# A change to a kernel

A Trainium2 kernel in raw Bass. Each change is traced through the code before it is run; then its result is given, and at the end why.

## The inputs

The reference program's inputs, by name, type and shape:

~~~text
x: float32 [16, 128, 256]
ctx_1024: float32 [16, 128, 256]
L0_xattn_Wq: float32 [256, 256]
L0_xattn_bq: float32 [256]
L0_xattn_Wk: float32 [256, 256]
L0_xattn_bk: float32 [256]
L0_xattn_Wv: float32 [256, 256]
L0_xattn_bv: float32 [256]
L0_xattn_Wo: float32 [256, 256]
L0_xattn_bo: float32 [256]
L0_ffn_wr: float32 [256, 8]
L0_ffn_br: float32 [8]
L0_ffn_w1: float32 [8, 256, 1024]
L0_ffn_b1: float32 [8, 1024]
L0_ffn_w2: float32 [8, 1024, 256]
L0_ffn_b2: float32 [8, 256]
~~~

## The kernel

This version passes the check below. Parts that the changes do not touch are left out, as marked.

~~~python
from contextlib import ExitStack
import concourse.bass as bass
from concourse import mybir
ALU = mybir.AluOpType
ACT = mybir.ActivationFunctionType
AX_X = mybir.AxisListType.X
F32 = mybir.dt.float32
F16 = mybir.dt.float16
I32 = mybir.dt.int32
class Batch:
    def __init__(self, half, parity):
        self.half, self.p, self.n = half, parity, half * 2 + parity
def cross_attention_moe_kernel(nc, x, ctxT, wqT, bqT, wkT, bkT, wvT, bv, woT, bo, wr, br, w1, b1T, w2, b2, out):
    NB, S, D = x.shape
    P = 128
    KC = D // P
    HEADS = 16
    HD = D // HEADS
    HG = P // HD
    QUAD = 4
    NQ = HEADS // QUAD
    E, _, F = w1.shape
    FC = F // P
    NTOK = NB * S
    TILES = NTOK // P
    SLOTS = (NTOK + E * (P - 1)) // P
    SLOTS_W = SLOTS + SLOTS % 2
    EPS = 1e-5
    SCALE = float(HD) ** -0.5
    NEWTON_STEPS = 3
    NEWTON_OPS = 3 + 3 * NEWTON_STEPS
    RSQRT_MAGIC = 0x5F3759DF
    OUT_OF_BOUNDS = 2 * NTOK
    SCAN = (NB - 1).bit_length()
    assert S == P and D == KC * P and E * TILES == P
    with ExitStack() as ctx:
        def sb(name, shape, dt=F32):
            return ctx.enter_context(nc.sbuf_tensor(name, shape, dt))
        def psum(name, shape, dt=F32):
            return ctx.enter_context(nc.psum_tensor(name, shape, dt))
        def sem(name):
            return ctx.enter_context(nc.semaphore(name))
# ... lines 43 to 47 left out
        wv_sb = sb("wv_sb", [P, KC, D])
        wo_sb = sb("wo_sb", [P, KC, D])
        wr_sb = sb("wr_sb", [P, KC, E])
        bq_sb = sb("bq_sb", [P, KC])
        bk_sb = sb("bk_sb", [P, KC])
# ... lines 53 to 55 left out
        ident = sb("ident", [P, P])
        before = sb("before", [P, P], F16)
# ... lines 58 to 66 left out
        x_sb = sb("x_sb", [P, 2, D])
        xb_sb = sb("xb_sb", [P, 2, D])
        ctx_sb = sb("ctx_sb", [P, 2, KC, P])
        xn = sb("xn", [P, D])
        xnT = sb("xnT", [P, KC, P])
        qT = sb("qT", [P, KC, P])
        kT = sb("kT", [P, KC, P])
        k_diag = sb("k_diag", [P, KC, HG, P])
        v_diag = sb("v_diag", [P, 2, KC, HG, P])
        probs = sb("probs", [P, HEADS, P])
        probsT = sb("probsT", [P, 2, QUAD * P])
# ... lines 78 to 83 left out
        oT = sb("oT", [P, 2, KC, P])
        record = sb("record", [P, 2, 2 * D])
# ... lines 86 to 104 left out
        PAD = E
# ... lines 106 to 129 left out
        h_sb = probsT[:].rearrange("p b k -> p (b k)")
        y_sb = record[:, 0].rearrange("p (b d) -> p b d", b=2)
        x1_b2 = record[:, 1].rearrange("p (b d) -> p b d", b=2)
        b2_sb = k_diag[:].rearrange("p c h s -> p (c h s)")[:, 0:E * D]
        banks = [psum(f"bank{i}", [P, 512]) for i in range(8)]
        S_BANK, O_BANK, T_BANK = banks[0:3], banks[3], banks[4:6]
        Y_BANK = banks[2:4]
        BANK_A, BANK_B = banks[6], banks[7]
        records = nc.dram_tensor("records", [NTOK, 2 * D], F32).ap()
        names = """consts_pool consts_dve wq_in wk_in wv_in wo_in wr_in bias_in w1_in w2_in b2_in
            xb_done k_ready k_taken v_ready v_taken xT_ready xT_taken q_ready q_taken
            stats1 aggr1 stats2 aggr2 newton xn_done xn2_done scores_ready max_done neg_done exp_done
            probsT_ready probsT_taken values_weighed recip_done recip_d_done rT_ready rT_taken oT_done
            y_ready x1_done x2T_ready x2T_taken logits_ready logits_taken
# ... lines 144 to 147 left out
        sm = {n: sem(n) for n in names}
        x_in = [sem("x_in0"), sem("x_in1")]
        ctx_in = [sem("ctx_in0"), sem("ctx_in1")]
        kdiag_in = [sem("kdiag_in0"), sem("kdiag_in1")]
        record_out = [sem("record_out0"), sem("record_out1")]
        gathered_in = [sem("gathered_in0"), sem("gathered_in1")]
        y_out = [sem("y_out0"), sem("y_out1")]
        KDIAG_DMAS = HG
        def held(eng, value):
            return value if isinstance(value, int) else eng.to_reg(value)
        def steps(eng, first, step, last):
            first()
            step(Batch(0, 0), Batch(0, 1), Batch(1, 0), None)
            with eng.Fori(0, NB // 2 - 2) as j:
                step(Batch(j, 1), Batch(j + 1, 0), Batch(j + 1, 1), Batch(j, 0))
                step(Batch(j + 1, 0), Batch(j + 1, 1), Batch(j + 2, 0), Batch(j, 1))
            h = NB // 2 - 1
            step(Batch(h - 1, 1), Batch(h, 0), Batch(h, 1), Batch(h - 1, 0))
            step(Batch(h, 0), Batch(h, 1), None, Batch(h - 1, 1))
            step(Batch(h, 1), None, None, Batch(h, 0))
            last(Batch(h, 1))
        def slots(eng, body):
            assert SLOTS % 2 == 1
            body(0, 0, 0)
            with eng.Fori(0, SLOTS // 2) as j:
                body(j * 2 + 1, 1, j)
                body(j * 2 + 2, 0, j + 1)
        block = ctx.enter_context(nc.Block())
        @block.sync
        def _(sp):
            def load(b):
                sp.dma_start(ctx_sb[:, b.p], ctxT[bass.ds(b.n, 1)].rearrange("o (c p) s -> p (o c) s", p=P)).then_inc(ctx_in[b.p], 16)
                sp.dma_start(x_sb[:, b.p], x[bass.ds(b.n, 1)].rearrange("o p d -> p (o d)")).then_inc(x_in[b.p], 16)
            def k_blocks(b):
                taken, scored = held(sp, b.n + 1), held(sp, b.n * NQ)
                sp.wait_ge(sm["consts_pool"], 3)
                sp.wait_ge(sm["k_taken"], taken)
                if not (isinstance(b.n, int) and b.n == 0):
                    sp.wait_ge(sm["scores_ready"], scored)
                for h in range(HG):
                    rows = slice(HD * h, HD * (h + 1))
                    sp.dma_start(k_diag[rows, :, h, :], kT[rows]).then_inc(kdiag_in[b.p], 16)
            def save_record(b):
                sp.wait_ge(sm["xn2_done"], b.n + 1)
                sp.dma_start(records[bass.ds(b.n * P, P), :], record[:, b.p]).then_inc(record_out[b.p], 16)
            def first():
                for b, names in ((Batch(0, 0), (("wk_in", wk_sb, wkT), ("wv_in", wv_sb, wvT), ("wq_in", wq_sb, wqT))),
                                 (Batch(0, 1), (("wo_in", wo_sb, woT),))):
                    load(b)
                    for name, dst, src in names:
                        sp.dma_start(dst[:], src.rearrange("(c p) n -> p c n", p=P)).then_inc(sm[name], 16)
                sp.dma_start(wr_sb[:], wr.rearrange("(c p) e -> p c e", p=P)).then_inc(sm["wr_in"], 16)
                k_blocks(Batch(0, 0))
            def step(b, nxt, after, prev):
                if after is not None:
                    sp.wait_ge(sm["v_ready"], b.n + 1)
                    sp.wait_ge(sm["xn_done"], b.n + 1)
                    sp.wait_ge(sm["xb_done"], b.n + 1)
                    load(after)
                if nxt is not None:
                    k_blocks(nxt)
                if prev is not None:
                    save_record(prev)
            def last(b):
                save_record(b)
                sp.dma_start(b2_sb, b2.rearrange("(o n) -> o n", o=1).broadcast_to([P, E * D])).then_inc(sm["b2_in"], 16)
            steps(sp, first, step, last)
        @block.gpsimd
        def _(pool):
            g = nc.gpsimd
            g.memset(k_diag[:], 0.0)
            g.memset(v_diag[:], 0.0)
            g.memset(ident[:], 0.0)
            g.memset(before[:], 1.0)
            g.memset(ends[:], 0.0)
            g.memset(seen[:], 0.0).then_inc(sm["consts_pool"], 1)
            pool.wait_ge(sm["consts_pool"], 1)
            g.affine_select(out=ident[:], in_=ident[:], compare_op=ALU.not_equal, fill=1.0, base=0,
                            pattern=[[-1, P]], channel_multiplier=1)
# ... lines 227 to 232 left out
            g.iota(tok_i[:], pattern=[[P, NB]], base=1, channel_multiplier=1)
            g.iota(slot_i[:], pattern=[[1, SLOTS_W]], base=0, channel_multiplier=0).then_inc(sm["consts_pool"], 1)
            pool.wait_ge(sm["consts_pool"], 2)
            g.tensor_copy(iota_row[:], iota_i[:])
            g.tensor_copy(iota_part[:], iota_part_i[:])
            g.tensor_copy(rev[:], rev_i[:])
            g.tensor_copy(tok1[:], tok_i[:])
            g.tensor_copy(slot_f[:], slot_i[:]).then_inc(sm["consts_pool"], 1)
            def add_bo(b, used):
                pool.wait_ge(x_in[b.p], (b.half + 1) * 16)
                if used is not None:
                    pool.wait_ge(sm["x1_done"], used.n + 1)
                g.tensor_tensor(xb_sb[:, b.p], x_sb[:, b.p], bo_sb[:], ALU.add).then_inc(sm["xb_done"], 1)
            pool.wait_ge(sm["bias_in"], 16 * 6)
            add_bo(Batch(0, 0), None)
            add_bo(Batch(0, 1), None)
            with pool.Fori(0, NB // 2 - 1) as j:
                add_bo(Batch(j + 1, 0), Batch(j, 0))
                add_bo(Batch(j + 1, 1), Batch(j, 1))
            def scatter(s, p, j):
                if not (isinstance(j, int) and j == 0):
                    pool.wait_ge(y_out[p], j * 16)
                g.tensor_copy(s_idx[:, p], scatter_i[:, bass.ds(s, 1)]).then_inc(sm["scattered"], 1)
                count = held(pool, s + 1)
                pool.wait_ge(sm["index_done"], 2)
                pool.wait_ge(sm["scattered"], count)
                pool.wait_ge(sm["ye_done"], count)
                g.indirect_dma_start(out=out[:, :], out_offset=bass.IndirectOffsetOnAxis(ap=s_idx[:, p], axis=0),
                                     in_=y_sb[:, p], in_offset=None, bounds_check=NTOK - 1, oob_is_err=False)\
                    .then_inc(y_out[p], 16)
            def gather(s, p, wait_used=True):
                if wait_used:
                    pool.wait_ge(sm["b2_done"], s - 1)
                    pool.wait_ge(sm["xeT_taken"], s - 1)
                g.tensor_copy(g_idx[:, p], gather_i[:, bass.ds(s, 1)]).then_inc(sm["idx_copied"], 1)
                copied = held(pool, s + 1)
# ... lines 269 to 295 left out
        def _(act):
            a = nc.scalar
            def rep(v, n):
                return v.rearrange("(o n) -> o n", o=1).broadcast_to([P, n])
# ... lines 300 to 303 left out
            act.dma_start(br_sb[:], rep(br, E)).then_inc(sm["bias_in"], 16)
            act.dma_start(b1_sb[:], b1T).then_inc(sm["bias_in"], 16)
            def load_expert(b):
                e = bass.ds(b.half, 1)
                if b.p == 0:
                    act.dma_start(w1_sb[:, e].rearrange("p o c f -> p (o c) f"),
                                  w1[e].rearrange("o (c p) f -> p (o c) f", p=P)).then_inc(sm["w1_in"], 16)
                else:
                    act.dma_start(w2_sb[:, e].rearrange("p o c d -> p (o c) d"),
                                  w2[e].rearrange("o (c p) d -> p (o c) d", p=P)).then_inc(sm["w2_in"], 16)
            def exps(b, q):
                act.wait_ge(sm["neg_done"], b.n * NQ + (q + 1))
                for i in range(QUAD):
                    h = QUAD * q + i
                    ins = a.activation(probs[:, h], S_BANK[q % 3][:, P * i:P * (i + 1)], ACT.Exp, scale=SCALE,
                                       bias=neg_max[:, h:h + 1], accum_out=sums[:, b.p, h:h + 1])
                ins.then_inc(sm["exp_done"], 1)
            def take_k(b, prev):
                act.wait_ge(sm["k_ready"], b.n + 1)
                if prev is not None:
                    act.wait_ge(kdiag_in[prev.p], (prev.half + 1) * (16 * KDIAG_DMAS))
                for c in range(KC):
                    ins = a.activation(kT[:, c], BANK_B[:, P * c:P * (c + 1)], ACT.Identity,
                                       bias=bk_sb[:, c:c + 1])
                ins.then_inc(sm["k_taken"], 1)
            def take_xT(b):
                act.wait_ge(sm["xT_ready"], b.n + 1)
                a.copy(xnT[:], BANK_A[:, 0:D].rearrange("p (c s) -> p c s", c=KC)).then_inc(sm["xT_taken"], 1)
            def take_q(b):
                act.wait_ge(sm["q_ready"], b.n + 1)
                for c in range(KC):
                    ins = a.activation(qT[:, c], BANK_A[:, P * c:P * (c + 1)], ACT.Identity,
                                       bias=bq_sb[:, c:c + 1])
                ins.then_inc(sm["q_taken"], 1)
            def take_x2T(b):
                act.wait_ge(sm["x2T_ready"], b.n + 1)
                a.copy(x2T[:], BANK_B[:, 0:D].rearrange("p (c s) -> p c s", c=KC)).then_inc(sm["x2T_taken"], 1)
            def take_probsT(b, q):
                act.wait_ge(sm["probsT_ready"], b.n * NQ + (q + 1))
                if q >= 2:
                    act.wait_ge(sm["values_weighed"], b.n * NQ + (q - 1))
                elif not (isinstance(b.n, int) and b.n == 0):
                    act.wait_ge(sm["values_weighed"], b.n * NQ + (q - 1))
                a.copy(probsT[:, q % 2], T_BANK[q % 2][:]).then_inc(sm["probsT_taken"], 1)
            def take_rT(b):
                act.wait_ge(sm["rT_ready"], b.n + 1)
                a.copy(recipsT[:], O_BANK[:, D:2 * D].rearrange("p (c s) -> p c s", c=KC)).then_inc(sm["rT_taken"], 1)
            def first():
                act.wait_ge(sm["bias_in"], 16 * 6)
                take_k(Batch(0, 0), None)
                take_xT(Batch(0, 0))
                take_q(Batch(0, 0))
            def step(b, nxt, after, prev):
                load_expert(b)
                for q in range(NQ - 1):
                    exps(b, q)
                if nxt is not None:
                    take_k(nxt, b)
                take_probsT(b, 0)
                if nxt is not None:
                    take_xT(nxt)
                exps(b, NQ - 1)
                take_probsT(b, 1)
                if nxt is not None:
                    take_q(nxt)
                take_probsT(b, 2)
                if prev is not None:
                    take_x2T(prev)
                take_probsT(b, 3)
                take_rT(b)
            def last(b):
                take_x2T(b)
            steps(act, first, step, last)
            with nc.scalar.register("slot_expert_act") as reg:
                def expert_gelu(s, p, j):
                    a.reg_load(reg, slot_e_i[0:1, bass.ds(s, 1)])
                    e = nc.s_assert_within(a.snap(reg), 0, E - 1)
                    for c in range(FC):
                        if c % 4 == 0:
                            act.wait_ge(sm["hT_ready"], s * 2 + (c // 4 + 1))
                        ins = a.activation(hT[:, c], T_BANK[c // 4][:, P * (c % 4):P * (c % 4 + 1)], ACT.Gelu,
                                           bias=b1_sb[:, bass.ds(e * FC + c, 1)])
# ... lines 386 to 390 left out
        def _(dve):
            v = nc.vector
            LN2, LN1 = 0, 1
            def stats_of(src, col, name, count):
                count = held(dve, count)
                v.bn_stats(stats[:, col], src).then_inc(sm["stats" + name], 1)
                dve.wait_ge(sm["consts_dve"], 1)
                dve.wait_ge(sm["stats" + name], count)
                v.bn_aggr(mean_var[:, col], stats[:, col]).then_inc(sm["aggr" + name], 1)
            def stats_x(b):
                dve.wait_ge(x_in[b.p], (b.half + 1) * 16)
                if not isinstance(b.n, int) or b.n > 0:
                    dve.wait_ge(sm["xn_done"], b.n)
                stats_of(x_sb[:, b.p], LN1, "1", b.n + 1)
            def inverse_roots(turn):
                n = [0]
                def link(ins):
                    n[0] += 1
                    ins.then_inc(sm["newton"], 1)
                    dve.wait_ge(sm["newton"], turn * NEWTON_OPS + n[0])
                link(v.tensor_scalar(nw_v[:], mean_var[:, :, 1], EPS, None, ALU.add))
                link(v.tensor_scalar(nw_i[:], nw_v[:].bitcast(I32), 1, None, ALU.logical_shift_right))
                link(v.tensor_scalar(nw_y[:].bitcast(I32), nw_i[:], -1, RSQRT_MAGIC, ALU.mult, ALU.add))
                for _ in range(NEWTON_STEPS):
                    link(v.tensor_tensor(nw_t[:], nw_y[:], nw_y[:], ALU.mult))
                    link(v.scalar_tensor_tensor(out=nw_u[:], in0=nw_t[:], scalar=-0.5, in1=nw_v[:],
                                                op0=ALU.mult, op1=ALU.mult))
                    link(v.scalar_tensor_tensor(out=nw_y[:], in0=nw_u[:], scalar=1.5, in1=nw_y[:],
                                                op0=ALU.add, op1=ALU.mult))
            def normalize(dst, src, col, done):
                v.tensor_scalar(dst, src, mean_var[:, col, 0:1], nw_y[:, col:col + 1],
                                ALU.subtract, ALU.mult).then_inc(done, 1)
            def maxima(b, q):
                dve.wait_ge(sm["scores_ready"], b.n * NQ + (q + 1))
                hs = slice(QUAD * q, QUAD * (q + 1))
                v.tensor_reduce(row_max[:, hs], S_BANK[q % 3][:].rearrange("p (h k) -> p h k", k=P), AX_X,
                                ALU.max).then_inc(sm["max_done"], 1)
                dve.wait_ge(sm["max_done"], b.n * NQ + (q + 1))
                v.tensor_scalar(neg_max[:, hs], row_max[:, hs], -SCALE, None, ALU.mult).then_inc(sm["neg_done"], 1)
            def residual(b):
                dve.wait_ge(sm["y_ready"], b.n + 1)
                dve.wait_ge(sm["xb_done"], b.n + 1)
                if not isinstance(b.n, int) or b.n >= 2:
                    if isinstance(b.n, int):
                        dve.wait_ge(record_out[b.p], b.half * 16)
                    else:
                        dve.wait_ge(record_out[b.p], b.half * 16)
                v.tensor_tensor(record[:, b.p, 0:D], BANK_A[:, 0:D], xb_sb[:, b.p], ALU.add)\
                    .then_inc(sm["x1_done"], 1)
                dve.wait_ge(sm["x1_done"], b.n + 1)
                stats_of(record[:, b.p, 0:D], LN2, "2", b.n + 1)
            def take_v(b):
                dve.wait_ge(sm["v_ready"], b.n + 1)
                for c in range(KC):
                    blocks = v_diag[:, b.p, c].rearrange("p h (i d) -> p (h i) d", d=HD)[:, ::HG + 1, :]
                    ins = v.tensor_tensor(blocks, BANK_B[:, P * c:P * (c + 1)].rearrange("p (h d) -> p h d", d=HD),
                                          bv_sb[:, P * c:P * (c + 1)].rearrange("p (h d) -> p h d", d=HD), ALU.add)
                ins.then_inc(sm["v_taken"], 1)
            def take_logits(b):
                dve.wait_ge(sm["logits_ready"], b.n + 1)
                v.tensor_tensor(logits[:, bass.ds(b.n, 1)].rearrange("p o e -> p (o e)"), BANK_A[:, 0:E], br_sb[:],
                                ALU.add).then_inc(sm["logits_taken"], 1)
            def reciprocals(b):
                dve.wait_ge(sm["exp_done"], (b.n + 1) * NQ)
                v.reciprocal(recips[:], sums[:, b.p]).then_inc(sm["recip_done"], 1)
                dve.wait_ge(sm["recip_done"], b.n + 1)
                v.tensor_copy(recips_d[:], recips[:].unsqueeze(2).broadcast_to([P, HEADS, HD]))\
                    .then_inc(sm["recip_d_done"], 1)
            def normalize_heads(b):
                dve.wait_ge(sm["rT_taken"], b.n + 1)
                dve.wait_ge(sm["values_weighed"], (b.n + 1) * NQ)
                v.tensor_tensor(oT[:, b.p], O_BANK[:, 0:D].rearrange("p (c s) -> p c s", c=KC), recipsT[:],
                                ALU.mult).then_inc(sm["oT_done"], 1)
            def first():
                v.memset(mean_var[:], 1.0).then_inc(sm["consts_dve"], 1)
                dve.wait_ge(sm["consts_dve"], 1)
                dve.wait_ge(sm["consts_pool"], 3)
                dve.wait_ge(sm["bias_in"], 16 * 6)
                b = Batch(0, 0)
                stats_x(b)
                dve.wait_ge(sm["aggr1"], 1)
                inverse_roots(0)
                normalize(xn[:], x_sb[:, 0], LN1, sm["xn_done"])
                take_v(b)
                stats_x(Batch(0, 1))
                dve.wait_ge(sm["aggr1"], 2)
                inverse_roots(1)
            def step(b, nxt, after, prev):
                if nxt is not None:
                    dve.wait_ge(sm["xT_ready"], b.n + 1)
                    normalize(xn[:], x_sb[:, nxt.p], LN1, sm["xn_done"])
                for q in range(NQ - 1):
                    maxima(b, q)
                if prev is not None:
                    residual(prev)
                maxima(b, NQ - 1)
                if after is not None:
                    stats_x(after)
                    dve.wait_ge(sm["aggr1"], after.n + 1)
                if prev is not None:
                    dve.wait_ge(sm["aggr2"], prev.n + 1)
                inverse_roots(b.n + 2)
                if nxt is not None:
                    take_v(nxt)
                if prev is not None:
                    normalize(record[:, prev.p, D:2 * D], record[:, prev.p, 0:D], LN2, sm["xn2_done"])
                reciprocals(b)
                if prev is not None:
                    take_logits(prev)
                normalize_heads(b)
            def last(b):
                residual(b)
                dve.wait_ge(sm["aggr2"], b.n + 1)
                inverse_roots(b.n + 3)
                normalize(record[:, b.p, D:2 * D], record[:, b.p, 0:D], LN2, sm["xn2_done"])
                take_logits(b)
            steps(dve, first, step, last)
            n = [0]
            def link(ins):
                n[0] += 1
                ins.then_inc(sm["table"], 1)
                dve.wait_ge(sm["table"], n[0])
# ... lines 513 to 573 left out
                def take_xe(s, p):
                    dve.wait_ge(sm["xeT_ready"], s + 1)
                    v.tensor_copy(xeT[:, p], BANK_A[:, 0:D].rearrange("p (c s) -> p c s", c=KC))\
                        .then_inc(sm["xeT_taken"], 1)
                def take_h(s):
                    for c in range(2):
                        dve.wait_ge(sm["h_ready"], s * 2 + (c + 1))
                        v.tensor_copy(h_sb[:, 512 * c:512 * (c + 1)], S_BANK[c][:]).then_inc(sm["h_taken"], 1)
                def add_b2(s, p, j):
                    v.reg_load(reg, slot_e_i[0:1, bass.ds(s, 1)])
                    e = nc.s_assert_within(v.snap(reg), 0, E - 1)
                    dve.wait_ge(gathered_in[p], (j + 1) * 16)
                    v.tensor_tensor(x1_b2[:, p], gathered[:, p, 0:D], b2_sb[:, bass.ds(e * D, D)], ALU.add)\
                        .then_inc(sm["b2_done"], 1)
                def finish(s, p, j):
                    dve.wait_ge(sm["b2_done"], s + 1)
                    dve.wait_ge(sm["ye_ready"], s + 1)
                    if not (isinstance(j, int) and j == 0):
                        dve.wait_ge(y_out[p], j * 16)
                    v.tensor_tensor(y_sb[:, p], x1_b2[:, p], Y_BANK[p][:, 0:D], ALU.add)\
                        .then_inc(sm["ye_done"], 1)
# ... lines 595 to 616 left out
        def _(pe):
            t = nc.tensor
            def project_k(b):
                pe.wait_ge(ctx_in[b.p], (b.half + 1) * 16)
                for m in range(KC):
                    for c in range(KC):
                        ins = t.matmul(BANK_B[:, P * m:P * (m + 1)], wk_sb[:, c, P * m:P * (m + 1)], ctx_sb[:, b.p, c],
                                       start=(c == 0), stop=(c == KC - 1))
                ins.then_inc(sm["k_ready"], 1)
            def project_v(b):
                for c in range(KC):
                    ins = t.matmul(BANK_B[:, 0:D], ctx_sb[:, b.p, c], wv_sb[:, c], start=(c == 0), stop=(c == KC - 1))
                ins.then_inc(sm["v_ready"], 1)
            def turn_x(b):
                pe.wait_ge(sm["xn_done"], b.n + 1)
                for c in range(KC):
                    ins = t.transpose(BANK_A[:, P * c:P * (c + 1)], xn[:, P * c:P * (c + 1)], ident[:])
                ins.then_inc(sm["xT_ready"], 1)
            def project_q(b):
                pe.wait_ge(sm["xT_taken"], b.n + 1)
                for m in range(KC):
                    for c in range(KC):
                        ins = t.matmul(BANK_A[:, P * m:P * (m + 1)], wq_sb[:, c, P * m:P * (m + 1)], xnT[:, c],
                                       start=(c == 0), stop=(c == KC - 1))
                ins.then_inc(sm["q_ready"], 1)
            def scores(b, qs, first):
                if qs[0] == 0:
                    pe.wait_ge(sm["q_taken"], b.n + 1)
                    pe.wait_ge(kdiag_in[b.p], (b.half + 1) * (16 * KDIAG_DMAS))
                for q in qs:
                    if q == NQ - 1:
                        pe.wait_ge(sm["exp_done"], b.n * NQ + 1)
                    elif q == 0 and not first:
                        pe.wait_ge(sm["exp_done"], b.n * NQ)
                    c, h = q * QUAD // HG, q * QUAD % HG
                    t.matmul(S_BANK[q % 3][:], qT[:, c], k_diag[:, c, h:h + QUAD].rearrange("p h k -> p (h k)"),
                             start=True, stop=True).then_inc(sm["scores_ready"], 1)
            def project_o(b):
                pe.wait_ge(sm["oT_done"], b.n + 1)
                for c in range(KC):
                    ins = t.matmul(BANK_A[:, 0:D], oT[:, b.p, c], wo_sb[:, c], start=(c == 0), stop=(c == KC - 1))
                ins.then_inc(sm["y_ready"], 1)
            def turn_x2(b):
                pe.wait_ge(sm["xn2_done"], b.n + 1)
                for c in range(KC):
                    ins = t.transpose(BANK_B[:, P * c:P * (c + 1)], record[:, b.p, D + P * c:D + P * (c + 1)], ident[:])
                ins.then_inc(sm["x2T_ready"], 1)
            def route(b):
                pe.wait_ge(sm["x2T_taken"], b.n + 1)
                for c in range(KC):
                    ins = t.matmul(BANK_A[:, 0:E], x2T[:, c], wr_sb[:, c], start=(c == 0), stop=(c == KC - 1))
                ins.then_inc(sm["logits_ready"], 1)
            def turn_probs(b, q):
                pe.wait_ge(sm["exp_done"], b.n * NQ + (q + 1))
                if not (isinstance(b.n, int) and b.n == 0 and q < 2):
                    pe.wait_ge(sm["probsT_taken"], b.n * NQ + q - 1)
                for i in range(QUAD):
                    ins = t.transpose(T_BANK[q % 2][:, P * i:P * (i + 1)], probs[:, QUAD * q + i], ident[:])
                ins.then_inc(sm["probsT_ready"], 1)
            def weigh_values(b, q):
                pe.wait_ge(sm["probsT_taken"], b.n * NQ + (q + 1))
                for i in range(QUAD):
                    c, h = divmod(q * QUAD + i, HG)
                    ins = t.matmul(O_BANK[:, P * c:P * (c + 1)], v_diag[:, b.p, c, h], probsT[:, q % 2, P * i:P * (i + 1)],
                                   start=(h == 0), stop=(h == HG - 1))
                ins.then_inc(sm["values_weighed"], 1)
            def turn_recips(b):
                pe.wait_ge(sm["recip_d_done"], b.n + 1)
                flat = recips_d[:].rearrange("p h d -> p (h d)")
                for c in range(KC):
                    ins = t.transpose(O_BANK[:, D + P * c:D + P * (c + 1)], flat[:, P * c:P * (c + 1)], ident[:])
                ins.then_inc(sm["rT_ready"], 1)
            def first():
                b = Batch(0, 0)
                pe.wait_ge(sm["consts_pool"], 3)
                pe.wait_ge(sm["wk_in"], 16)
                project_k(b)
                turn_x(b)
                pe.wait_ge(sm["k_taken"], 1)
                pe.wait_ge(sm["wv_in"], 16)
                project_v(b)
                pe.wait_ge(sm["wq_in"], 16)
                project_q(b)
                pe.wait_ge(sm["v_taken"], 1)
                pe.wait_ge(sm["wo_in"], 16)
                pe.wait_ge(sm["wr_in"], 16)
            def step(b, nxt, after, prev):
                scores(b, range(NQ - 1), prev is None)
                if prev is not None:
                    pe.wait_ge(sm["oT_done"], b.n)
                    if not (isinstance(b.n, int) and b.n < 2):
                        pe.wait_ge(sm["logits_taken"], b.n - 1)
                    project_o(prev)
                scores(b, [NQ - 1], prev is None)
                if nxt is not None:
                    if prev is not None and not (isinstance(b.n, int) and b.n < 2):
                        pe.wait_ge(sm["x2T_taken"], b.n - 1)
                    project_k(nxt)
                turn_probs(b, 0)
                if nxt is not None:
                    if prev is not None:
                        pe.wait_ge(sm["x1_done"], b.n)
                    turn_x(nxt)
                turn_probs(b, 1)
                if nxt is not None:
                    pe.wait_ge(sm["k_taken"], nxt.n + 1)
                    project_v(nxt)
                weigh_values(b, 0)
                if nxt is not None:
                    project_q(nxt)
                turn_probs(b, 2)
                weigh_values(b, 1)
                if prev is not None:
                    if nxt is not None:
                        pe.wait_ge(sm["v_taken"], nxt.n + 1)
                    turn_x2(prev)
                turn_probs(b, 3)
                weigh_values(b, 2)
                if prev is not None:
                    if nxt is not None:
                        pe.wait_ge(sm["q_taken"], nxt.n + 1)
                    else:
                        pe.wait_ge(sm["x1_done"], b.n)
                    route(prev)
                weigh_values(b, 3)
                turn_recips(b)
            def last(b):
                pe.wait_ge(sm["logits_taken"], b.n)
                project_o(b)
                turn_x2(b)
                pe.wait_ge(sm["x1_done"], b.n + 1)
                route(b)
            steps(pe, first, step, last)
            pe.wait_ge(sm["onehot_done"], 1)
# ... lines 751 to 753 left out
            t.matmul(BANK_B[:, 0:NB * E], ones[:], seen[:, SCAN % 2, 0:NB].rearrange("p b e -> p (b e)"),
                     start=False, stop=True).then_inc(sm["rank_ready"], 1)
            t.matmul(BANK_A[:, 0:E], ones[:], seen[:, SCAN % 2, NB], start=True, stop=True).then_inc(sm["total_ready"], 1)
            for b in range(NB):
                pe.wait_ge(sm["hot_done"], 2 * b + 2)
# ... lines 759 to 767 left out
            def turn_xe(s, p, j):
                pe.wait_ge(gathered_in[p], (j + 1) * 16)
                if not (isinstance(s, int) and s == 0):
                    pe.wait_ge(sm["xeT_taken"], s)
                for c in range(KC):
                    ins = t.transpose(BANK_A[:, P * c:P * (c + 1)], gathered[:, p, D + P * c:D + P * (c + 1)], ident[:])
                ins.then_inc(sm["xeT_ready"], 1)
# ... lines 775 to 801 left out
                def expert_of(reg, s):
                    t.reg_load(reg, slot_e_i[0:1, bass.ds(s, 1)])
                    return nc.s_assert_within(t.snap(reg), 0, E - 1)
# ... lines 805 to 828 left out
def kernel(x, ctx_1024, L0_xattn_Wq, L0_xattn_bq, L0_xattn_Wk, L0_xattn_bk, L0_xattn_Wv, L0_xattn_bv, L0_xattn_Wo,
# ... lines 830 to 834 left out
    E, F = np.asarray(L0_ffn_b1).shape
# ... lines 836 to 848 left out
    args = [nc.dram_tensor(f"in_{k}", v.shape, F32, kind="ExternalInput").ap() for k, v in arrays.items()]
    out = nc.dram_tensor("out", [x.shape[0] * x.shape[1], x.shape[2]], F32, kind="ExternalOutput").ap()
# ... lines 851 to 854 left out
~~~

## The check

Each version is built for the chip and then run in the instruction-level simulator with its race detector on. The run must end, and the outputs must be finite and agree with the reference within bounds. A version can fail by a data race, a semaphore race, a deadlock, NaN or inf, wrong values, a read of memory that it has not written, or a refusal by the build. The simulator fills memory that was never written with NaN and refuses most reads of bytes that still belong to an earlier tile.

## Change 1, to the kernel above

~~~diff
--- before.py
+++ after.py
@@ -6,6 +6,7 @@
 AX_X = mybir.AxisListType.X
 F32 = mybir.dt.float32
 F16 = mybir.dt.float16
+BF16 = mybir.dt.bfloat16
 I32 = mybir.dt.int32
 class Batch:
     def __init__(self, half, parity):
@@ -31,6 +32,9 @@
     NEWTON_OPS = 3 + 3 * NEWTON_STEPS
     RSQRT_MAGIC = 0x5F3759DF
     OUT_OF_BOUNDS = 2 * NTOK
+    PARTS = 3
+    PRODUCTS = PARTS * (PARTS + 1) // 2
+    SR = PRODUCTS * HD
     SCAN = (NB - 1).bit_length()
     assert S == P and D == KC * P and E * TILES == P
     with ExitStack() as ctx:
@@ -71,7 +75,10 @@
         xnT = sb("xnT", [P, KC, P])
         qT = sb("qT", [P, KC, P])
         kT = sb("kT", [P, KC, P])
-        k_diag = sb("k_diag", [P, KC, HG, P])
+        q_parts = sb("q_parts", [P, PARTS, KC * P], BF16)
+        k_parts = sb("k_parts", [P, PARTS, KC * P], BF16)
+        stacks = sb("stacks", [P, 2, HG, KC, P], BF16)
+        q_stack, k_stack = stacks[:, 0], stacks[:, 1]
         v_diag = sb("v_diag", [P, 2, KC, HG, P])
         probs = sb("probs", [P, HEADS, P])
         probsT = sb("probsT", [P, 2, QUAD * P])
@@ -130,14 +137,15 @@
         h_sb = probsT[:].rearrange("p b k -> p (b k)")
         y_sb = record[:, 0].rearrange("p (b d) -> p b d", b=2)
         x1_b2 = record[:, 1].rearrange("p (b d) -> p b d", b=2)
-        b2_sb = k_diag[:].rearrange("p c h s -> p (c h s)")[:, 0:E * D]
+        b2_sb = stacks[:].rearrange("p o h c s -> p (o h c s)").bitcast(F32)[:, 0:E * D]
         banks = [psum(f"bank{i}", [P, 512]) for i in range(8)]
         S_BANK, O_BANK, T_BANK = banks[0:3], banks[3], banks[4:6]
         Y_BANK = banks[2:4]
         BANK_A, BANK_B = banks[6], banks[7]
         records = nc.dram_tensor("records", [NTOK, 2 * D], F32).ap()
+        q_turn, k_turn = (nc.dram_tensor(n, [PARTS * HD, HG * KC * P], BF16).ap() for n in ("q_turn", "k_turn"))
         names = """consts_pool consts_dve wq_in wk_in wv_in wo_in wr_in bias_in w1_in w2_in b2_in
-            xb_done k_ready k_taken v_ready v_taken xT_ready xT_taken q_ready q_taken
+            xb_done k_split q_split k_parted q_parted k_turned q_turned k_stacked q_stacked k_ready v_ready v_taken xT_ready xT_taken q_ready q_taken
             stats1 aggr1 stats2 aggr2 newton xn_done xn2_done scores_ready max_done neg_done exp_done
             probsT_ready probsT_taken values_weighed recip_done recip_d_done rT_ready rT_taken oT_done
             y_ready x1_done x2T_ready x2T_taken logits_ready logits_taken
@@ -148,11 +156,10 @@
         sm = {n: sem(n) for n in names}
         x_in = [sem("x_in0"), sem("x_in1")]
         ctx_in = [sem("ctx_in0"), sem("ctx_in1")]
-        kdiag_in = [sem("kdiag_in0"), sem("kdiag_in1")]
         record_out = [sem("record_out0"), sem("record_out1")]
         gathered_in = [sem("gathered_in0"), sem("gathered_in1")]
         y_out = [sem("y_out0"), sem("y_out1")]
-        KDIAG_DMAS = HG
+        STACKED = 16 * PARTS
         def held(eng, value):
             return value if isinstance(value, int) else eng.to_reg(value)
         def steps(eng, first, step, last):
@@ -178,15 +185,33 @@
             def load(b):
                 sp.dma_start(ctx_sb[:, b.p], ctxT[bass.ds(b.n, 1)].rearrange("o (c p) s -> p (o c) s", p=P)).then_inc(ctx_in[b.p], 16)
                 sp.dma_start(x_sb[:, b.p], x[bass.ds(b.n, 1)].rearrange("o p d -> p (o d)")).then_inc(x_in[b.p], 16)
-            def k_blocks(b):
-                taken, scored = held(sp, b.n + 1), held(sp, b.n * NQ)
-                sp.wait_ge(sm["consts_pool"], 3)
-                sp.wait_ge(sm["k_taken"], taken)
+            def turn_parts(b, parts, turned, split, parted, turn):
+                out = turned.rearrange("(t d) (h f) -> t h d f", t=PARTS, h=HG)
+                for i in range(PARTS):
+                    if i == 0:
+                        sp.wait_ge(sm[split], b.n + 1)
+                    else:
+                        sp.wait_ge(sm[parted], b.n * PARTS + (i + 1))
+                    sp.dma_start(out[i], parts[:, i]).then_inc(sm[turn], 16)
+            def stack(b, dst, turned, turn, stacked, is_q):
+                done, scored = held(sp, (b.n + 1) * STACKED), held(sp, b.n * NQ)
+                sp.wait_ge(sm[turn], done)
                 if not (isinstance(b.n, int) and b.n == 0):
                     sp.wait_ge(sm["scores_ready"], scored)
-                for h in range(HG):
-                    rows = slice(HD * h, HD * (h + 1))
-                    sp.dma_start(k_diag[rows, :, h, :], kT[rows]).then_inc(kdiag_in[b.p], 16)
+                row = 0
+                for i in range(PARTS):
+                    n = (PARTS - i) * HD
+                    if is_q:
+                        src = turned.rearrange("(t d) f -> t d f", t=PARTS)[i:i + 1].broadcast_to([PARTS - i, HD, HG * KC * P])
+                    else:
+                        src = turned[0:n]
+                    sp.dma_start(dst[row:row + n].rearrange("p h c s -> p (h c s)"), src).then_inc(sm[stacked], 16)
+                    row += n
+            def make_stacks(b):
+                turn_parts(b, q_parts, q_turn, "q_split", "q_parted", "q_turned")
+                turn_parts(b, k_parts, k_turn, "k_split", "k_parted", "k_turned")
+                stack(b, q_stack, q_turn, "q_turned", "q_stacked", True)
+                stack(b, k_stack, k_turn, "k_turned", "k_stacked", False)
             def save_record(b):
                 sp.wait_ge(sm["xn2_done"], b.n + 1)
                 sp.dma_start(records[bass.ds(b.n * P, P), :], record[:, b.p]).then_inc(record_out[b.p], 16)
@@ -197,7 +222,7 @@
                     for name, dst, src in names:
                         sp.dma_start(dst[:], src.rearrange("(c p) n -> p c n", p=P)).then_inc(sm[name], 16)
                 sp.dma_start(wr_sb[:], wr.rearrange("(c p) e -> p c e", p=P)).then_inc(sm["wr_in"], 16)
-                k_blocks(Batch(0, 0))
+                make_stacks(Batch(0, 0))
             def step(b, nxt, after, prev):
                 if after is not None:
                     sp.wait_ge(sm["v_ready"], b.n + 1)
@@ -205,7 +230,7 @@
                     sp.wait_ge(sm["xb_done"], b.n + 1)
                     load(after)
                 if nxt is not None:
-                    k_blocks(nxt)
+                    make_stacks(nxt)
                 if prev is not None:
                     save_record(prev)
             def last(b):
@@ -215,7 +240,6 @@
         @block.gpsimd
         def _(pool):
             g = nc.gpsimd
-            g.memset(k_diag[:], 0.0)
             g.memset(v_diag[:], 0.0)
             g.memset(ident[:], 0.0)
             g.memset(before[:], 1.0)
@@ -243,12 +267,26 @@
                 if used is not None:
                     pool.wait_ge(sm["x1_done"], used.n + 1)
                 g.tensor_tensor(xb_sb[:, b.p], x_sb[:, b.p], bo_sb[:], ALU.add).then_inc(sm["xb_done"], 1)
-            pool.wait_ge(sm["bias_in"], 16 * 6)
-            add_bo(Batch(0, 0), None)
-            add_bo(Batch(0, 1), None)
-            with pool.Fori(0, NB // 2 - 1) as j:
-                add_bo(Batch(j + 1, 0), Batch(j, 0))
-                add_bo(Batch(j + 1, 1), Batch(j, 1))
+            def split(b, whole, parts, split, parted):
+                flat = whole[:].rearrange("p c s -> p (c s)")
+                pool.wait_ge(sm[split], b.n + 1)
+                g.tensor_tensor(flat, flat, parts[:, 0], ALU.subtract).then_inc(sm[parted], 1)
+                pool.wait_ge(sm[parted], b.n * PARTS + 1)
+                g.tensor_copy(parts[:, 1], flat).then_inc(sm[parted], 1)
+                pool.wait_ge(sm[parted], b.n * PARTS + 2)
+                g.tensor_tensor(parts[:, 2], flat, parts[:, 1], ALU.subtract).then_inc(sm[parted], 1)
+            def first():
+                b = Batch(0, 0)
+                pool.wait_ge(sm["bias_in"], 16 * 6)
+                split(b, kT, k_parts, "k_split", "k_parted")
+                split(b, qT, q_parts, "q_split", "q_parted")
+                add_bo(b, None)
+            def step(b, nxt, after, prev):
+                if nxt is not None:
+                    split(nxt, qT, q_parts, "q_split", "q_parted")
+                    split(nxt, kT, k_parts, "k_split", "k_parted")
+                    add_bo(nxt, prev)
+            steps(pool, first, step, lambda b: None)
             def scatter(s, p, j):
                 if not (isinstance(j, int) and j == 0):
                     pool.wait_ge(y_out[p], j * 16)
@@ -318,23 +356,23 @@
                     ins = a.activation(probs[:, h], S_BANK[q % 3][:, P * i:P * (i + 1)], ACT.Exp, scale=SCALE,
                                        bias=neg_max[:, h:h + 1], accum_out=sums[:, b.p, h:h + 1])
                 ins.then_inc(sm["exp_done"], 1)
-            def take_k(b, prev):
-                act.wait_ge(sm["k_ready"], b.n + 1)
-                if prev is not None:
-                    act.wait_ge(kdiag_in[prev.p], (prev.half + 1) * (16 * KDIAG_DMAS))
-                for c in range(KC):
-                    ins = a.activation(kT[:, c], BANK_B[:, P * c:P * (c + 1)], ACT.Identity,
-                                       bias=bk_sb[:, c:c + 1])
-                ins.then_inc(sm["k_taken"], 1)
+            def take_split(b, ready, turned, split, bank, bias, whole, parts):
+                act.wait_ge(sm[ready], b.n + 1)
+                if not (isinstance(b.n, int) and b.n == 0):
+                    act.wait_ge(sm[turned], b.n * STACKED)
+                for c in range(KC):
+                    a.activation(parts[:, 0, P * c:P * (c + 1)], bank[:, P * c:P * (c + 1)], ACT.Identity,
+                                 bias=bias[:, c:c + 1])
+                for c in range(KC):
+                    ins = a.activation(whole[:, c], bank[:, P * c:P * (c + 1)], ACT.Identity, bias=bias[:, c:c + 1])
+                ins.then_inc(sm[split], 1)
+            def take_k(b):
+                take_split(b, "k_ready", "k_turned", "k_split", BANK_B, bk_sb, kT, k_parts)
+            def take_q(b):
+                take_split(b, "q_ready", "q_turned", "q_split", BANK_A, bq_sb, qT, q_parts)
             def take_xT(b):
                 act.wait_ge(sm["xT_ready"], b.n + 1)
-                a.copy(xnT[:], BANK_A[:, 0:D].rearrange("p (c s) -> p c s", c=KC)).then_inc(sm["xT_taken"], 1)
-            def take_q(b):
-                act.wait_ge(sm["q_ready"], b.n + 1)
-                for c in range(KC):
-                    ins = a.activation(qT[:, c], BANK_A[:, P * c:P * (c + 1)], ACT.Identity,
-                                       bias=bq_sb[:, c:c + 1])
-                ins.then_inc(sm["q_taken"], 1)
+                a.copy(xnT[:], BANK_A[:, D:2 * D].rearrange("p (c s) -> p c s", c=KC)).then_inc(sm["xT_taken"], 1)
             def take_x2T(b):
                 act.wait_ge(sm["x2T_ready"], b.n + 1)
                 a.copy(x2T[:], BANK_B[:, 0:D].rearrange("p (c s) -> p c s", c=KC)).then_inc(sm["x2T_taken"], 1)
@@ -350,22 +388,23 @@
                 a.copy(recipsT[:], O_BANK[:, D:2 * D].rearrange("p (c s) -> p c s", c=KC)).then_inc(sm["rT_taken"], 1)
             def first():
                 act.wait_ge(sm["bias_in"], 16 * 6)
-                take_k(Batch(0, 0), None)
+                take_k(Batch(0, 0))
                 take_xT(Batch(0, 0))
                 take_q(Batch(0, 0))
             def step(b, nxt, after, prev):
                 load_expert(b)
-                for q in range(NQ - 1):
-                    exps(b, q)
-                if nxt is not None:
-                    take_k(nxt, b)
-                take_probsT(b, 0)
                 if nxt is not None:
                     take_xT(nxt)
+                exps(b, 0)
+                if nxt is not None:
+                    take_q(nxt)
+                exps(b, 1)
+                if nxt is not None:
+                    take_k(nxt)
+                exps(b, 2)
+                take_probsT(b, 0)
                 exps(b, NQ - 1)
                 take_probsT(b, 1)
-                if nxt is not None:
-                    take_q(nxt)
                 take_probsT(b, 2)
                 if prev is not None:
                     take_x2T(prev)
@@ -431,11 +470,8 @@
                 dve.wait_ge(sm["y_ready"], b.n + 1)
                 dve.wait_ge(sm["xb_done"], b.n + 1)
                 if not isinstance(b.n, int) or b.n >= 2:
-                    if isinstance(b.n, int):
-                        dve.wait_ge(record_out[b.p], b.half * 16)
-                    else:
-                        dve.wait_ge(record_out[b.p], b.half * 16)
-                v.tensor_tensor(record[:, b.p, 0:D], BANK_A[:, 0:D], xb_sb[:, b.p], ALU.add)\
+                    dve.wait_ge(record_out[b.p], b.half * 16)
+                v.tensor_tensor(record[:, b.p, 0:D], BANK_A[:, D:2 * D], xb_sb[:, b.p], ALU.add)\
                     .then_inc(sm["x1_done"], 1)
                 dve.wait_ge(sm["x1_done"], b.n + 1)
                 stats_of(record[:, b.p, 0:D], LN2, "2", b.n + 1)
@@ -443,7 +479,7 @@
                 dve.wait_ge(sm["v_ready"], b.n + 1)
                 for c in range(KC):
                     blocks = v_diag[:, b.p, c].rearrange("p h (i d) -> p (h i) d", d=HD)[:, ::HG + 1, :]
-                    ins = v.tensor_tensor(blocks, BANK_B[:, P * c:P * (c + 1)].rearrange("p (h d) -> p h d", d=HD),
+                    ins = v.tensor_tensor(blocks, BANK_B[:, D + P * c:D + P * (c + 1)].rearrange("p (h d) -> p h d", d=HD),
                                           bv_sb[:, P * c:P * (c + 1)].rearrange("p (h d) -> p h d", d=HD), ALU.add)
                 ins.then_inc(sm["v_taken"], 1)
             def take_logits(b):
@@ -475,10 +511,9 @@
                 stats_x(Batch(0, 1))
                 dve.wait_ge(sm["aggr1"], 2)
                 inverse_roots(1)
+                dve.wait_ge(sm["xT_ready"], 1)
+                normalize(xn[:], x_sb[:, 1], LN1, sm["xn_done"])
             def step(b, nxt, after, prev):
-                if nxt is not None:
-                    dve.wait_ge(sm["xT_ready"], b.n + 1)
-                    normalize(xn[:], x_sb[:, nxt.p], LN1, sm["xn_done"])
                 for q in range(NQ - 1):
                     maxima(b, q)
                 if prev is not None:
@@ -490,6 +525,9 @@
                 if prev is not None:
                     dve.wait_ge(sm["aggr2"], prev.n + 1)
                 inverse_roots(b.n + 2)
+                if after is not None:
+                    dve.wait_ge(sm["xT_ready"], b.n + 2)
+                    normalize(xn[:], x_sb[:, after.p], LN1, sm["xn_done"])
                 if nxt is not None:
                     take_v(nxt)
                 if prev is not None:
@@ -625,12 +663,12 @@
                 ins.then_inc(sm["k_ready"], 1)
             def project_v(b):
                 for c in range(KC):
-                    ins = t.matmul(BANK_B[:, 0:D], ctx_sb[:, b.p, c], wv_sb[:, c], start=(c == 0), stop=(c == KC - 1))
+                    ins = t.matmul(BANK_B[:, D:2 * D], ctx_sb[:, b.p, c], wv_sb[:, c], start=(c == 0), stop=(c == KC - 1))
                 ins.then_inc(sm["v_ready"], 1)
             def turn_x(b):
                 pe.wait_ge(sm["xn_done"], b.n + 1)
                 for c in range(KC):
-                    ins = t.transpose(BANK_A[:, P * c:P * (c + 1)], xn[:, P * c:P * (c + 1)], ident[:])
+                    ins = t.transpose(BANK_A[:, D + P * c:D + P * (c + 1)], xn[:, P * c:P * (c + 1)], ident[:])
                 ins.then_inc(sm["xT_ready"], 1)
             def project_q(b):
                 pe.wait_ge(sm["xT_taken"], b.n + 1)
@@ -641,20 +679,22 @@
                 ins.then_inc(sm["q_ready"], 1)
             def scores(b, qs, first):
                 if qs[0] == 0:
-                    pe.wait_ge(sm["q_taken"], b.n + 1)
-                    pe.wait_ge(kdiag_in[b.p], (b.half + 1) * (16 * KDIAG_DMAS))
+                    pe.wait_ge(sm["q_stacked"], (b.n + 1) * STACKED)
+                    pe.wait_ge(sm["k_stacked"], (b.n + 1) * STACKED)
                 for q in qs:
                     if q == NQ - 1:
                         pe.wait_ge(sm["exp_done"], b.n * NQ + 1)
                     elif q == 0 and not first:
                         pe.wait_ge(sm["exp_done"], b.n * NQ)
-                    c, h = q * QUAD // HG, q * QUAD % HG
-                    t.matmul(S_BANK[q % 3][:], qT[:, c], k_diag[:, c, h:h + QUAD].rearrange("p h k -> p (h k)"),
-                             start=True, stop=True).then_inc(sm["scores_ready"], 1)
+                    for i in range(QUAD):
+                        c, h = divmod(q * QUAD + i, HG)
+                        ins = t.matmul(S_BANK[q % 3][:, P * i:P * (i + 1)], q_stack[0:SR, h, c], k_stack[0:SR, h, c],
+                                       start=True, stop=True)
+                    ins.then_inc(sm["scores_ready"], 1)
             def project_o(b):
                 pe.wait_ge(sm["oT_done"], b.n + 1)
                 for c in range(KC):
-                    ins = t.matmul(BANK_A[:, 0:D], oT[:, b.p, c], wo_sb[:, c], start=(c == 0), stop=(c == KC - 1))
+                    ins = t.matmul(BANK_A[:, D:2 * D], oT[:, b.p, c], wo_sb[:, c], start=(c == 0), stop=(c == KC - 1))
                 ins.then_inc(sm["y_ready"], 1)
             def turn_x2(b):
                 pe.wait_ge(sm["xn2_done"], b.n + 1)
@@ -692,59 +732,54 @@
                 pe.wait_ge(sm["wk_in"], 16)
                 project_k(b)
                 turn_x(b)
-                pe.wait_ge(sm["k_taken"], 1)
                 pe.wait_ge(sm["wv_in"], 16)
                 project_v(b)
                 pe.wait_ge(sm["wq_in"], 16)
                 project_q(b)
-                pe.wait_ge(sm["v_taken"], 1)
                 pe.wait_ge(sm["wo_in"], 16)
                 pe.wait_ge(sm["wr_in"], 16)
             def step(b, nxt, after, prev):
+                if not (isinstance(b.n, int) and b.n < 2):
+                    pe.wait_ge(sm["x1_done"], b.n - 1)
+                if nxt is not None:
+                    turn_x(nxt)
                 scores(b, range(NQ - 1), prev is None)
-                if prev is not None:
-                    pe.wait_ge(sm["oT_done"], b.n)
-                    if not (isinstance(b.n, int) and b.n < 2):
+                if nxt is not None:
+                    if prev is not None and not (isinstance(b.n, int) and b.n < 2):
                         pe.wait_ge(sm["logits_taken"], b.n - 1)
-                    project_o(prev)
-                scores(b, [NQ - 1], prev is None)
-                if nxt is not None:
+                    project_q(nxt)
                     if prev is not None and not (isinstance(b.n, int) and b.n < 2):
                         pe.wait_ge(sm["x2T_taken"], b.n - 1)
                     project_k(nxt)
+                if prev is not None:
+                    project_o(prev)
+                scores(b, [NQ - 1], prev is None)
                 turn_probs(b, 0)
+                pe.wait_ge(sm["v_taken"], b.n + 1)
                 if nxt is not None:
-                    if prev is not None:
-                        pe.wait_ge(sm["x1_done"], b.n)
-                    turn_x(nxt)
+                    project_v(nxt)
                 turn_probs(b, 1)
-                if nxt is not None:
-                    pe.wait_ge(sm["k_taken"], nxt.n + 1)
-                    project_v(nxt)
                 weigh_values(b, 0)
-                if nxt is not None:
-                    project_q(nxt)
                 turn_probs(b, 2)
                 weigh_values(b, 1)
                 if prev is not None:
                     if nxt is not None:
-                        pe.wait_ge(sm["v_taken"], nxt.n + 1)
+                        pe.wait_ge(sm["k_split"], nxt.n + 1)
                     turn_x2(prev)
                 turn_probs(b, 3)
                 weigh_values(b, 2)
                 if prev is not None:
                     if nxt is not None:
-                        pe.wait_ge(sm["q_taken"], nxt.n + 1)
-                    else:
-                        pe.wait_ge(sm["x1_done"], b.n)
+                        pe.wait_ge(sm["q_split"], nxt.n + 1)
                     route(prev)
                 weigh_values(b, 3)
                 turn_recips(b)
             def last(b):
+                pe.wait_ge(sm["x1_done"], b.n)
+                project_o(b)
+                pe.wait_ge(sm["x2T_taken"], b.n)
+                turn_x2(b)
                 pe.wait_ge(sm["logits_taken"], b.n)
-                project_o(b)
-                turn_x2(b)
-                pe.wait_ge(sm["x1_done"], b.n + 1)
                 route(b)
             steps(pe, first, step, last)
             pe.wait_ge(sm["onehot_done"], 1)
~~~

### Trace

**Step 1. Hunks in order.**
- Constants: `BF16`, `PARTS = 3`, `PRODUCTS = 6`, `SR = 6 * HD`.
- SBUF: `k_diag` goes; `q_parts`, `k_parts` and `stacks` (bf16) arrive; `b2_sb` becomes a float32 view of `stacks`.
- DRAM: `q_turn` and `k_turn` arrive. Semaphores: `*_split`, `*_parted`, `*_turned`, `*_stacked` replace `k_taken` and `kdiag_in`, and the uses of `q_taken`.
- SP: `k_blocks` becomes `make_stacks`, a round trip through DRAM.
- Pool: the `k_diag` memset goes; `split` is added, and `add_bo` moves into `steps`.
- ACT: `take_split` writes a bf16 part and a float32 whole; `take_xT` reads `BANK_A[:, D:2 * D]`; the step order changes.
- DVE: `residual` reads `BANK_A[:, D:2 * D]`, `take_v` reads `BANK_B[:, D...]`; `normalize` into `xn` runs one step earlier.
- PE: v, xT and y move to upper bank halves; scores use one matmul per head; several waits go or move.

**Step 2. Sizes and operands.** The slices `[:, D:2 * D]` need 2D ≤ 512. With D = 256, KC = 2, HD = 16 and HG = 8, `SR` is 96 rows, within 128, starting at partition 0. `stacks` is 2·8·2·128·2 = 8192 bytes per partition; `k_diag` was 2·8·128·4 = 8192. The parts add 2·1536 bytes, a growth of 3 KiB. Both matmul operands are bf16, and Pool touches only SBUF.

**Step 3. Do the row groups pair correctly?** For i = 0, 1, 2 the q rows are part i repeated 3−i times, and the k rows are `turned[0:n]`, parts 0 to 2−i. That gives 3+2+1 = 6 products of 16 rows, covering rows 0 to 95. `out[i]` is (h, d, f) in DRAM against 128 partitions of 256 elements: the order h·16+d matches partition order. The two sides differ in rank but agree in element count; the Trainium skill does not say that ranks must agree. `stack` never writes rows 96 to 127, and `q_stack[0:SR, h, c]` does not read them.

**Step 4. Can a part be read early or overwritten late?** ACT increments `k_split` on its last activation, after writing part 0. Pool subtracts in place (`parted` 3b+1), copies part 1 (3b+2), then writes part 2 (3b+3). SP waits 3b+2 for i = 1 and 3b+3 for i = 2. For batch 1 ACT waits `turned` ≥ 48, all three DMAs of batch 0, the last of which follows all three Pool operations. The 48 is a full total, so no partial DMA count meets it.

**Step 5. Are the DRAM copies and `stacks` safe across batches?** `turn_parts` for batch 1 waits `q_split` ≥ 2. ACT reaches `take_q(nxt)` after `exps(b, 0)`, which needs `scores(0)`, and PE waits both `q_stacked` and `k_stacked` ≥ 48 there. The old reads of `q_turn` and `k_turn` are therefore complete. `stack` for batch 1 waits `scores_ready` ≥ 4, all four groups of batch 0. `b2` is loaded after `xn2_done` for the final batch, beyond the last scores.

**Step 6. Is there a waiting cycle?** Middle trip b: PE does `turn_x(b+1)`, whose `xn_done` came from DVE step b−1, then scores 0 to 2, then `project_q`, which needs ACT's `take_xT`, first in its step. `project_k` needs `ctx_in` from SP's previous step. `project_o` feeds `residual`; group 3 needs only `exps(b, 0)`. SP's `load(b+2)` needs `xb_done` b+1 from Pool's step b−1, whose wait on `x1_done` is met by DVE in step b−1. In trip 0, `add_bo(1, None)` waits on no user. The last trips drop `nxt` consistently. No cycle forms.

**Step 7. Upper halves by address.** `turn_x` over y: `pe.wait_ge(sm["x1_done"], b.n - 1)` orders it behind `residual`. y over xT: `project_q` already waited `xT_taken`. v over v: `pe.wait_ge(sm["v_taken"], b.n + 1)`. Lower halves: `route` waits `q_split`, `project_q` waits `logits_taken`, `project_k` waits `x2T_taken`. In the last step, with no `nxt`, `project_o(prev)` waits `oT_done`, which DVE increments after the earlier `take_logits`. Addresses do not overlap unordered.

**Step 8. Whole banks: is PE kept off a bank while another engine reads its other half?** The Trainium skill's PSUM page says TensorE writing and ScalarE or VectorE reading the same bank and quadrant collide even at disjoint columns, so ordering must be by bank, not address. In `first`, PE runs `project_k(b)` into `BANK_B[:, 0:D]` and increments `k_ready`. The removed line is `pe.wait_ge(sm["k_taken"], 1)`. What remains before `project_v` is `pe.wait_ge(sm["wv_in"], 16)`, a weight DMA. `project_v` writes `BANK_B[:, D:2 * D]` on all 128 partitions. ACT meanwhile, after `k_ready` ≥ 1, runs four activations reading `BANK_B[:, 0:D]`. Between `k_ready` and `k_split` no PE instruction waits for ACT: `turn_x` waits `xn_done`, which DVE makes without ACT. So the two accesses to one bank, all quadrants, are unordered.

**Step 9. Is it isolated?** In step 0 `turn_x(1)` waits `xn_done` ≥ 2, from DVE's `first`, and writes upper `BANK_A`. ACT's `take_q(0)` reads lower `BANK_A`, and `q_split` is not awaited before that write. `project_k(1)` writes lower `BANK_B` before `v_taken` ≥ 1 is awaited, while DVE's `take_v(0)` reads the upper half. In step b, `project_v(nxt)` runs without `k_split`, while `take_k(nxt)` may be reading. `turn_x(nxt)` also precedes the `logits_taken` wait, so DVE may be reading `BANK_A[:, 0:E]`. The pattern recurs in every batch.

**Step 10. Does the accumulation state suffer too?** PE finishes one accumulation group before starting another in these banks. The `start=True` that clears the bits of the whole bank thus never lands inside an open group, and sums stay intact.

**Step 11. Weighing.** The data flow, row layout, semaphore totals and address reuse hold. The fault is the loss of bank ordering: `project_v` into `BANK_B` against ACT's reads of `kT`'s source comes first, in the prologue, with no path between them on any schedule. The remaining doubt is whether the detector works by bank or by bytes; by bytes alone nothing found would fail. The forecast is a PSUM bank conflict, reported as a data race.

Verdict before the run: it fails with a data race (chance of passing: 36 in 100).

### Result

The version failed with a data race.

~~~text
PsumBankConflict: PSUM bank conflict (core 0): PE WRITE(bank7) and the earlier Activation READ(bank7) both use PSUM bank 7, partitions 0-31, and nothing orders them: the earlier instruction is Activation instruction #10 and engine PE is only synchronized with Activation instructions through #0.
Prior Instruction I-598 : ACT Activation out=[dt.float32@kT_set+128:[[256, 128], [1, 128]]] in=[dt.float32@bank7_set+128:[[512, 128], [1, 128]], dt.float32@bk_sb_set+1:[[2, 128], [1, 1]], 1, 0] func=ActivationFunctionType.Identity  update:S[k_split]++1
Current Instruction I-2207 :  PE Matmult wait:S[wv_in]>=16 out=[dt.float32@bank7_set+256:[[512, 128], [1, 256]]] in=[dt.float32@wv_sb_set:[[512, 128], [1, 256]], dt.float32@ctx_sb_set:[[512, 128], [1, 128]]] start_tensor_calc=True stop_tensor_calc=False tile_size=(128, 128) tile_position=(0, 0) 
~~~

## Trying a fix

Step 8 found this fault: bank 7 is `BANK_B`, the PE write at offset 256 is `project_v`, waiting only for `wv_in`, and Activation instruction #10 reads offset 128 for `k_split`. Step 9's siblings, `project_o` after `project_q` and the final `project_o` and `route` get whole-bank waits too.

~~~diff
--- before.py
+++ after.py
@@ -733,4 +733,5 @@
                 project_k(b)
                 turn_x(b)
+                pe.wait_ge(sm["k_split"], 1)
                 pe.wait_ge(sm["wv_in"], 16)
                 project_v(b)
@@ -741,6 +742,7 @@
             def step(b, nxt, after, prev):
                 if not (isinstance(b.n, int) and b.n < 2):
-                    pe.wait_ge(sm["x1_done"], b.n - 1)
+                    pe.wait_ge(sm["logits_taken"], b.n - 1)
                 if nxt is not None:
+                    pe.wait_ge(sm["q_split"], b.n + 1)
                     turn_x(nxt)
                 scores(b, range(NQ - 1), prev is None)
@@ -751,6 +753,9 @@
                     if prev is not None and not (isinstance(b.n, int) and b.n < 2):
                         pe.wait_ge(sm["x2T_taken"], b.n - 1)
+                    pe.wait_ge(sm["v_taken"], b.n + 1)
                     project_k(nxt)
                 if prev is not None:
+                    if nxt is not None:
+                        pe.wait_ge(sm["q_split"], nxt.n + 1)
                     project_o(prev)
                 scores(b, [NQ - 1], prev is None)
@@ -758,4 +763,5 @@
                 pe.wait_ge(sm["v_taken"], b.n + 1)
                 if nxt is not None:
+                    pe.wait_ge(sm["k_split"], nxt.n + 1)
                     project_v(nxt)
                 turn_probs(b, 1)
@@ -765,20 +771,19 @@
                 if prev is not None:
                     if nxt is not None:
-                        pe.wait_ge(sm["k_split"], nxt.n + 1)
+                        pe.wait_ge(sm["v_taken"], nxt.n + 1)
                     turn_x2(prev)
                 turn_probs(b, 3)
                 weigh_values(b, 2)
                 if prev is not None:
-                    if nxt is not None:
-                        pe.wait_ge(sm["q_split"], nxt.n + 1)
+                    pe.wait_ge(sm["x1_done"], b.n)
                     route(prev)
                 weigh_values(b, 3)
                 turn_recips(b)
             def last(b):
-                pe.wait_ge(sm["x1_done"], b.n)
+                pe.wait_ge(sm["logits_taken"], b.n)
                 project_o(b)
                 pe.wait_ge(sm["x2T_taken"], b.n)
                 turn_x2(b)
-                pe.wait_ge(sm["logits_taken"], b.n)
+                pe.wait_ge(sm["x1_done"], b.n + 1)
                 route(b)
             steps(pe, first, step, last)
~~~

Each PE group on `BANK_A` or `BANK_B` now follows the last reader of either half. The new wait for `q_split` needs only `exps(b, 0)` and the one for `k_split` only `exps(b, 1)`, whose scores are already issued, so no cycle is found. `v_taken` comes from the DVE's preceding step. The remaining risk is a fault hidden behind the first, in the DRAM round trip, its semaphore totals or the three-part arithmetic; the trace supports these, so passing is likelier than not. Chance of passing: 79 in 100.

The patched version passed the check.

The run confirms that the patched PE order satisfies the bank check and that no deadlock or value fault was hidden; it was not run on a chip. The patch cures the fault and keeps the split products and the bank halves. It gives up overlap of `project_v` with `take_k`, of `project_o` with `take_q`, and of `turn_x` with `take_logits` and, in step 0, with `take_q(0)`.

Two points of the forecast are off. "needs only `exps(b, 0)`" and "only `exps(b, 1)`": `take_q` and `take_k` also wait for `q_ready` and `k_ready`, and after batch 0 for `q_turned` and `k_turned`. The `v_taken` wait before `turn_x2(prev)` is met by DVE's current step. Some of the added waits were not needed: `xn2_done` already put `turn_x2(prev)` after `take_v(nxt)` and the final `route` after `residual`, and `oT_done` already put the final `project_o` after `take_logits`. No run tested a hunk alone.

## Why change 1 failed

The rule that decides the case is on the Trainium skill's PSUM page: accesses by two engines to one bank and quadrant must be ordered, disjoint columns included. Before the change, `pe.wait_ge(sm["k_taken"], 1)` put `project_v` behind `take_k`, since ACT raised `k_taken` with its last read of that batch's keys in the bank.

A chip would be harmed whenever the accesses overlap: that page measures PSUM_COLLISION and wrong data for the reader (not run here).

The trace in hindsight. The forecast was right. Step 8 decided it, and the message settles step 11's doubt whether checking is by bank.

Step 9 has one false item: "while DVE's `take_v(0)` reads the upper half". Before `project_k(1)`, PE runs `turn_x(1)`, which waits `xn_done` ≥ 2; DVE issues that `normalize` after `take_v(0)` on its in-order queue. Later `take_v` calls precede `reciprocals`, which `turn_recips` awaits. The patched version's `v_taken` wait before `project_k(nxt)` therefore only states an order that already held.

Step 9's other races are likely, not shown one by one: the patched version adds waits for `q_split` and `logits_taken` before `turn_x`, and puts `k_split` before `project_v`. The trace missed `project_o` against `take_q`; the patched version guards it with `q_split`. Step 8's "which DVE makes without ACT" is loose: DVE's `first` waits `bias_in`, which DMAs issued by ACT raise, but ACT issues them before its reads of the bank, so they order nothing here. Step 3's rank doubt is settled: the failing version reached simulation, and the patched version keeps those DMAs and passed.

To carry over. When a change moves PSUM results to another half of a bank and drops waits on that ground, check that every two accesses by different engines to one bank and quadrant are still ordered, one way or the other, whatever columns they touch.
